# A change to a kernel

A Trainium2 kernel in raw Bass. Each change is traced through the code before it is run; then its result is given, and at the end why.

## The inputs

From the reference program:

~~~python
kernel_name = 'mk_recurrent_d1_jaxref_r8_f1a464'
_drawn_inputs = setup_inputs
def setup_inputs(seed: int=0):
    np.random.seed(seed)
    _w = jnp.asarray
    def _L0_attn_setup():
        import jax, jax.numpy as jnp
        import numpy as np
        HIDDEN = 256
        HEADS = 16
        HEAD_DIM = HIDDEN // HEADS
        NEG = -10000000000.0
        key = jax.random.key(seed)
        k1, k2, k3 = jax.random.split(key, 3)
        x = jax.random.normal(k1, (2, 256, HIDDEN), dtype=jnp.float32)
        w_qkv = jax.random.normal(k2, (HIDDEN, 3 * HIDDEN), dtype=jnp.float32) / np.sqrt(HIDDEN)
        w_out = jax.random.normal(k3, (HIDDEN, HIDDEN), dtype=jnp.float32) / np.sqrt(HIDDEN)
        return {'x': x, 'w_qkv': w_qkv, 'w_out': w_out}
    _L0_attn_in = _L0_attn_setup()
    def _L0_ffn_setup():
        import jax, jax.numpy as jnp
        import numpy as np
        N_BLOCKS = 6
        DIM = 256
        HIDDEN = 4 * DIM
        LN_EPS = 1e-05
        W_SCALE = 0.02
        def _block(x, w1, b1, w2, b2):
            h = jax.nn.gelu(jnp.einsum('bsd,hd->bsh', x, w1) + b1, approximate=False)
            return jnp.einsum('bsh,dh->bsd', h, w2) + b2 + x
        def _layernorm(x, g, b):
            mu = jnp.mean(x, axis=-1, keepdims=True)
            var = jnp.mean(jnp.square(x - mu), axis=-1, keepdims=True)
            return (x - mu) * jax.lax.rsqrt(var + LN_EPS) * g + b
        key = jax.random.key(seed)
        ks = jax.random.split(key, 4)
        x = jax.random.normal(ks[0], (4, 256, DIM), dtype=jnp.float32)
        W1 = jax.random.normal(ks[1], (N_BLOCKS, HIDDEN, DIM), dtype=jnp.float32) * W_SCALE
        B1 = jnp.zeros((N_BLOCKS, HIDDEN), dtype=jnp.float32)
        W2 = jax.random.normal(ks[2], (N_BLOCKS, DIM, HIDDEN), dtype=jnp.float32) * W_SCALE
        B2 = jnp.zeros((N_BLOCKS, DIM), dtype=jnp.float32)
        LN_G = jnp.ones((N_BLOCKS - 1, DIM), dtype=jnp.float32)
        LN_B = jnp.zeros((N_BLOCKS - 1, DIM), dtype=jnp.float32)
        return {'x': x, 'W1': W1, 'B1': B1, 'W2': W2, 'B2': B2, 'LN_G': LN_G, 'LN_B': LN_B}
    _L0_ffn_in = _L0_ffn_setup()
    _d = {'L0_attn_x': _L0_attn_in['x'], 'L0_attn_w_qkv': _L0_attn_in['w_qkv'], 'L0_attn_w_out': _L0_attn_in['w_out'], 'L0_ffn_W1': _L0_ffn_in['W1'], 'L0_ffn_B1': _L0_ffn_in['B1'], 'L0_ffn_W2': _L0_ffn_in['W2'], 'L0_ffn_B2': _L0_ffn_in['B2'], 'L0_ffn_LN_G': _L0_ffn_in['LN_G'], 'L0_ffn_LN_B': _L0_ffn_in['LN_B']}
    _x0 = _d['L0_attn_x']
    _d['L0_attn_x'] = jax.random.normal(jax.random.fold_in(jax.random.key(seed), 1), (4, 1024, 256), dtype=_x0.dtype)
    del _x0
    return _d
def setup_inputs(seed=0):
    import zlib
    import numpy as np
    out = dict(_drawn_inputs(seed))
    spreads = {'L0_ffn_B1': (0.0, 0.8),
     'L0_ffn_B2': (0.0, 0.363),
     'L0_ffn_LN_G': (1.0, 0.568),
     'L0_ffn_LN_B': (0.0, 0.443)}
    factors = {}
    for name, (base, spread) in spreads.items():
        noise = np.random.default_rng([zlib.crc32(name.encode()), seed]).standard_normal(out[name].shape)
        drawn = base * np.exp(spread * noise) if base else spread * noise
        out[name] = jnp.asarray(drawn.astype(out[name].dtype))
    for name, factor in factors.items():
        out[name] = (out[name] * factor).astype(out[name].dtype)
    return out
~~~

## The kernel

This version passes the check below. Parts that the changes do not touch are left out, as marked.

~~~python
from contextlib import ExitStack
import concourse.bass as bass
from concourse import mybir
F32 = mybir.dt.float32
F32R = mybir.dt.float32r
BF16 = mybir.dt.bfloat16
ALU = mybir.AluOpType
ACT = mybir.ActivationFunctionType
AX_X = mybir.AxisListType.X
P = 128
BATCH, SEQ, DIM = 4, 1024, 256
TOK = BATCH * SEQ
HEADS, HD = 16, 16
HALVES = DIM // P
GT = 512
TILES = GT // P
GROUPS = TOK // GT
PAIRS = GROUPS // 2
BLOCKS = 6
HID = 4 * DIM
CH = HID // P
EPS = 1e-5
HG = 4
QT = SEQ // P
BANK = 512
PARTS = 2
STACK = 3 * HD
ROWS = STACK + PARTS
# ... lines 29 to 35 stand in the diff
NEG = -1.0e30
class Bufs:
    def __init__(self, nc, ctx):
        self.nc, self.ctx = nc, ctx
    def sb(self, name, shape, dt=F32):
        return self.ctx.enter_context(self.nc.sbuf_tensor(name, shape, dt))
    def ps(self, name, shape, dt=F32):
        return self.ctx.enter_context(self.nc.psum_tensor(name, shape, dt))
    def sem(self, name):
        return self.ctx.enter_context(self.nc.semaphore(name))
def max_pieces():
    pieces = []
    for qt in range(QT):
        for half in range(1 + qt // HG):
            keys = min(P * (qt + 1) - BANK * half, BANK)
            columns = min(BANK // keys, PAIR)
            pieces += [(qt, half, c, columns, keys) for c in range(0, PAIR, columns)]
    return pieces
PIECES = max_pieces()
NP = len(PIECES)
TURN_AFTER = 4
STORES = 2 * PARTS * 16
def lay_out_stacks(sp, scratch, ones, n, laid):
    bt, hg = divmod(n, HG)
    for to, src, order in ((scratch["sq"], scratch["q"], (0, 0, 1)), (scratch["sk"], scratch["k"], (0, 1, 0))):
        for side in range(2):
            first = HG * HD * hg + PAIR * HD * side
            for r, part in enumerate(order):
                rows = src[first:first + PAIR * HD, part, SEQ * bt:SEQ * (bt + 1)].rearrange("(c d) n -> d c n", d=HD)
                sp.dma_start(to[n, SIDE * side + r * HD:SIDE * side + (r + 1) * HD, :, :], rows).then_inc(laid, 16)
    for side in range(2):
        to = scratch["sk"][n, SIDE * side + STACK:SIDE * side + ROWS, :, :].rearrange("a c (t q) -> a (c t) q", q=P)
        sp.dma_start(to, ones[:].broadcast_to([PARTS, PAIR * QT, P])).then_inc(laid, 16)
LAYING = 2 * 2 * 3 + 2
def load_stacks(sp, scratch, to_q, to_k, n, loaded):
    for to, src in ((to_q, scratch["sq"]), (to_k, scratch["sk"])):
        for side in range(2):
            rows = slice(SIDE * side, SIDE * side + ROWS)
# ... lines 74 to 81 stand in the diff
        s.q, s.k = stack_views(keep["mq"]), stack_views(keep["mk"])
        s.apart = None
        s.causal, s.ident = keep["causal"], keep["ident"]
        s.unused = b.sb("x_unused", [P, 2, 2, BANK], BF16)
        s.mx = [b.sb(f"x_mx{u}", [P, 2, HG, QT]) for u in range(2)]
        s.nm = b.sb("x_nm", [P, PARTS, HG * QT])
        s.nmt = b.sb("x_nmt", [PARTS * HG * QT, P])
        s.loaded = [b.sem(f"x_loaded{u}") for u in range(2)]
        s.done, s.maxed = b.sem("x_done"), b.sem("x_maxed")
        s.chain, s.nm_ready, s.stored = b.sem("x_chain"), b.sem("x_nm_ready"), b.sem("x_stored")
        s.visits = []
        for m in range(N_GROUPS):
            for p in range(NP):
                s.visits.append((m, p))
                if m and p == TURN_AFTER:
                    s.visits.append((m - 1, NP))
        s.visits.append((N_GROUPS - 1, NP))
        s.at = {visit: i for i, visit in enumerate(s.visits)}
    def of_side(s, m, side):
        return s.apart[m % 2] if side and m < AHEAD else s.q[m % 2]
    def load(s, sp, m):
        if m >= 2:
            sp.wait_ge(s.done, s.at[m - 2, NP - 1] + 1)
        for side in range(2):
            rows = slice(SIDE * side, SIDE * side + STACK)
            sp.dma_start(s.of_side(m, side)[rows, :, :].bitcast(F32), s.scratch["sq"][m, rows, :, :]).then_inc(s.loaded[m % 2], 16)
            sp.dma_start(s.k[m % 2][rows, :, :].bitcast(F32), s.scratch["sk"][m, rows, :, :]).then_inc(s.loaded[m % 2], 16)
    def store(s, sp, m):
        sp.wait_ge(s.maxed, 2 * s.at[m, NP] + 2)
        for part in range(PARTS):
            for side in range(2):
                first = part * HG * QT + side * PAIR * QT
                row = SIDE * side + STACK + part
                to = s.scratch["sq"][m, row:row + 1, :, :].rearrange("a c (t q) -> a (c t) q", q=P)
                sp.dma_start(to, s.nmt[first:first + PAIR * QT, :]).then_inc(s.stored, 16)
    def pe_visit(s, pe, s_ps, v, whole):
        m, p = s.visits[v]
        if p == NP:
            pe.wait_ge(s.nm_ready, m + 1)
            pe.wait_ge(s.maxed, 2 * v)
            s.nc.tensor.transpose(s_ps[0:PARTS * HG * QT, 0, 0:P], s.nm[:].rearrange("p a m -> p (a m)"), s.ident[:]).then_inc(s.done, 1)
            return
        if p == 0:
            pe.wait_ge(s.loaded[m % 2], LOADS * 16 * (m // 2 + 1))
        qt, half, first, columns, keys = PIECES[p]
        for c in range(columns):
            for side in range(2):
                if c == 0 and v:
                    pe.wait_ge(s.maxed, 2 * v - 1 + side)
                rows = slice(0, P) if whole else slice(SIDE * side, SIDE * side + STACK)
# ... lines 132 to 134 left out
    def dve_visit(s, dve, s_ps, v):
        m, p = s.visits[v]
        dve.wait_ge(s.done, v + 1)
        if p == NP:
            if m:
                dve.wait_ge(s.stored, STORES * m)
            s.nc.vector.tensor_copy(s.nmt[:], s_ps[0:PARTS * HG * QT, 0, 0:P]).then_inc(s.maxed, 2)
            return
        qt, half, first, columns, keys = PIECES[p]
        mx = s.mx[m % 2]
        if qt // HG != half:
            s.nc.vector.reduce_max(mx[:, half, first::PAIR, qt], s_ps[:, :, 0:keys], AX_X).then_inc(s.maxed, 2)
        else:
            for side in range(2):
                for c in range(columns):
                    h = PAIR * side + first + c
                    i = s.nc.vector.tensor_tensor_reduce(s.unused[:, v % 2, side, c * keys:(c + 1) * keys], s_ps[:, side, c * keys:(c + 1) * keys],
                                                         s.causal[:, BANK - keys:BANK], 1.0, NEG, ALU.add, ALU.max, mx[:, half, h:h + 1, qt])
# ... lines 153 to 155 left out
    def dve_negate(s, dve, m, step):
        mx, nc = s.mx[m % 2], s.nc
        flat = mx[:, 0, :, :].rearrange("p h t -> p (h t)")
        if step == 0:
            dve.wait_ge(s.maxed, 2 * s.at[m, NP - 1] + 2)
            nc.vector.tensor_tensor(mx[:, 0, :, QT // 2:QT], mx[:, 0, :, QT // 2:QT], mx[:, 1, :, QT // 2:QT], ALU.max).then_inc(s.chain, 1)
        elif step == 1:
# ... lines 163 to 167 left out
def weight_piece(sp, keep, w1t, w2t, i, g, loaded):
    w1v = w1t.rearrange("i (c p) h -> i p c h", p=P)
    sp.dma_start(keep["raw1"][g % 2][:], w1v[i][:, :, P * g:P * (g + 1)]).then_inc(loaded[g % 2], 16)
    sp.dma_start(keep["raw2"][g % 2][:], w2t[i, P * g:P * (g + 1), :]).then_inc(loaded[g % 2], 16)
def split_piece(nc, dve, keep, par, g, high, high_count):
    cols = slice(P * g, P * (g + 1))
    w1h, w1l, w2h, w2l = (keep[n][par] for n in ("w1h", "w1l", "w2h", "w2l"))
    raw1, raw2 = keep["raw1"][g % 2], keep["raw2"][g % 2]
    nc.vector.tensor_copy(w1h[:, :, cols], raw1[:])
    nc.vector.tensor_copy(w2h[:, g, :], raw2[:]).then_inc(high, 1)
# ... lines 178 to 185 stand in the diff
        w_raw = b.sb("p_w_raw", [P, HALVES, 3 * DIM])
# ... lines 187 to 195 stand in the diff
        rstd = [b.sb(f"p_rstd{u}", [P, TILES]) for u in range(2)]
        tr_ps = b.ps("p_tr_ps", [P, HALVES, GT])
        qk_ps = [b.ps(f"p_qk_ps{m}", [P, GT]) for m in range(4)]
# ... lines 199 to 212 stand in the diff
        block = ctx.enter_context(nc.Block())
        @block.sync
        def _(sp):
            xg = x.rearrange("(g j p) d -> g p j d", p=P, j=TILES)
            def load_x(g):
                sp.dma_start(xres[:, TILES * g:TILES * (g + 1), :], xg[g]).then_inc(x_loaded[g], 16)
            load_x(0)
            sp.dma_start(w_raw[:], wqkv.rearrange("(c p) n -> p c n", p=P)).then_inc(w_loaded, 16)
            load_x(1)
            for g in range(2):
# ... lines 223 to 245 stand in the diff
            nc.gpsimd.memset(keep["mhalf"][:], -0.5).then_inc(half_ready, 1)
            nc.gpsimd.memset(keep["causal"][:], 0.0).then_inc(half_ready, 1)
            nc.gpsimd.memset(keep["ones"][:], 1.0)
            pool.wait_ge(ident_ready, 1)
            nc.gpsimd.affine_select(out=ident[:], in_=ident[:], compare_op=ALU.not_equal, fill=1.0,
                                    base=0, pattern=[[-1, P]], channel_multiplier=1).then_inc(ident_ready, 1)
            pool.wait_ge(half_ready, 2)
            diagonal = keep["causal"][:, BANK - P:BANK]
# ... lines 254 to 260 stand in the diff
        @block.vector
        def _(dve):
            def statistics(g):
                u = g % 2
                dve.wait_ge(x_loaded[g], 16)
                for j in range(TILES):
                    i = nc.vector.bn_stats(stats[u][:, j, :], xres[:, TILES * g + j, :])
                i.then_inc(stats_done, 1)
                dve.wait_ge(stats_done, g + 1)
                for j in range(TILES):
# ... lines 271 to 273 left out
                nc.vector.tensor_scalar(var[u][:], mv[u][:, :, 1], EPS, None, ALU.add).then_inc(var_ready, 1)
            def norm(g):
                u = g % 2
                dve.wait_ge(rstd_ready, g + 1)
                for j in range(TILES):
                    i = nc.vector.tensor_scalar(xres[:, TILES * g + j, :], xres[:, TILES * g + j, :], mv[u][:, j, 0:1],
# ... lines 280 to 286 left out
            def split_low(g, m):
                to = part[g % 2][m]
# ... lines 289 to 299 left out
            for g in range(GROUPS):
                if g + 1 < GROUPS:
# ... lines 302 to 304 left out
                if g + 2 < GROUPS:
                    statistics(g + 2)
                if g + 1 < GROUPS:
# ... lines 308 to 313 left out
        def _(act):
            def high(g):
# ... lines 316 to 318 left out
                nc.scalar.activation(gth[g % 2][:], tr_ps[:], ACT.Copy).then_inc(high_done, 1)
            def part0(g, m):
                act.wait_ge(qk_done, 4 * g + m + 1)
                if g >= 2:
                    act.wait_ge(part_stored[g % 2][m], 16 * (g // 2))
                nc.scalar.activation(part[g % 2][m][:, 0, :], qk_ps[m][:], ACT.Copy,
                                     scale=0.25 if m < 2 else 1.0).then_inc(part0_done, 1)
            high(0)
            for g in range(GROUPS):
                part0(g, 0)
                part0(g, 1)
                if g + 1 < GROUPS:
                    high(g + 1)
                part0(g, 2)
# ... lines 333 to 342 stand in the diff
            def transpose(g):
                pe.wait_ge(normed, g + 1)
                if g:
                    pe.wait_ge(low_done, g)
                for c in range(HALVES):
                    for j in range(TILES):
                        i = nc.tensor.transpose(tr_ps[:, c, j * P:(j + 1) * P], xres[:, TILES * g + j, c * P:(c + 1) * P], ident[:])
# ... lines 350 to 352 left out
            for g in range(GROUPS):
                u = g % 2
                pe.wait_ge(low_done, g + 1)
                for m in range(4):
                    if m == 2 and g + 1 < GROUPS:
# ... lines 358 to 360 left out
                    cols = slice(P * m, P * m + P)
# ... lines 362 to 367 left out
                if g:
                    pe.wait_ge(v_copied, g)
                for j in range(TILES):
                    for c in range(HALVES):
                        for t, w in ((gth, wh), (gth, wl), (gtl, wh)):
                            first = c == 0 and t is gth and w is wh
                            i = nc.tensor.matmul(v_ps[:, j, :], t[u][:, c, j * P:(j + 1) * P],
                                                 w[:, c, 2 * DIM:3 * DIM], start=(first and j % 2 == 0),
                                                 stop=(c == HALVES - 1 and t is gtl), skip_group_check=True)
                i.then_inc(v_done, 1)
def mlp(nc, w1t, w2t, b1, b2, ln_g, ln_b, scratch, keep, search):
    xres, ident = keep["xres"], keep["ident"]
    sq, sk = stack_views(keep["sq"]), stack_views(keep["sk"])
    w1h, w1l, w2h, w2l = (keep[n] for n in ("w1h", "w1l", "w2h", "w2l"))
    SLOTS = BLOCKS * GROUPS
    CHUNKS = CH * SLOTS
    LAST = GROUPS * (BLOCKS - 1)
    NORMED = LAST
    with ExitStack() as ctx:
        b = Bufs(nc, ctx)
        b1s = [b.sb(f"m_b1s{u}", [P, CH]) for u in range(2)]
        b2s = [b.sb(f"m_b2s{u}", [P, 1, DIM]) for u in range(2)]
        lng = [b.sb(f"m_lng{u}", [P, 1, DIM]) for u in range(2)]
        lnb = [b.sb(f"m_lnb{u}", [P, 1, DIM]) for u in range(2)]
        xth = [b.sb(f"m_xth{u}", [P, HALVES, GT], F32R) for u in range(2)]
        xtl = [b.sb(f"m_xtl{u}", [P, HALVES, GT], F32R) for u in range(2)]
        hid = [b.sb(f"m_hid{k}", [P, GT]) for k in range(2)]
        hidh = [b.sb(f"m_hidh{k}", [P, GT], F32R) for k in range(4)]
        hidl = [b.sb(f"m_hidl{k}", [P, GT], F32R) for k in range(4)]
        stats = b.sb("m_stats", [P, TILES, 6])
        mv = b.sb("m_mv", [P, TILES, 2])
        var = b.sb("m_var", [P, TILES])
        rstd = b.sb("m_rstd", [P, TILES])
        h_ps = [b.ps(f"m_h_ps{k}", [P, GT]) for k in range(2)]
        y_ps = b.ps("m_y_ps", [P, TILES, DIM])
        tr_ps = b.ps("m_tr_ps", [P, HALVES, GT])
        s_ps = b.ps("m_s_ps", [P, 2, BANK])
        raw_loaded = [b.sem(f"m_raw_loaded{u}") for u in range(2)]
        bias_loaded = [b.sem(f"m_bias_loaded{u}") for u in range(2)]
        ln_loaded = [b.sem(f"m_ln_loaded{u}") for u in range(2)]
        w_high, w_split = b.sem("m_w_high"), b.sem("m_w_split")
        w1_done, gelu_done, low_done = b.sem("m_w1_done"), b.sem("m_gelu_done"), b.sem("m_low_done")
        w2_done, y_added, b2_added = b.sem("m_w2_done"), b.sem("m_y_added"), b.sem("m_b2_added")
        stats_done, mean_done, var_ready = b.sem("m_stats_done"), b.sem("m_mean_done"), b.sem("m_var_ready")
        rstd_ready, scaled, x_ready = b.sem("m_rstd_ready"), b.sem("m_scaled"), b.sem("m_x_ready")
# ... lines 413 to 422 stand in the diff
        @block.sync
        def _(sp):
            def load_bias(i):
                sp.dma_start(b1s[i % 2][:], b1[i]).then_inc(bias_loaded[i % 2], 16)
                sp.dma_start(b2s[i % 2][:, 0, :], b2[i:i + 1, :].broadcast_to([P, DIM])).then_inc(bias_loaded[i % 2], 16)
            def load_ln(i):
# ... lines 429 to 440 stand in the diff
                    sp.wait_ge(w_split, t - 1)
                if t < LAST:
                    weight_piece(sp, keep, w1t, w2t, i + 1, g, raw_loaded)
                if g == 1 and t < LAST:
                    if i >= 2:
                        sp.wait_ge(x_ready, GROUPS * (i - 1))
                    load_ln(i)
# ... lines 448 to 453 stand in the diff
                    sp.wait_ge(keep["laid"], N_GROUPS * LAYING * 16)
                for m in range(N_GROUPS):
                    if SLOT_OF.get(search.at[m, NP]) == t - 1:
                        search.store(sp, m)
# ... lines 458 to 474 stand in the diff
                i, g = divmod(t, GROUPS)
                xx = xres[:, TILES * g:TILES * (g + 1), :]
                if g == 0:
                    pool.wait_ge(bias_loaded[i % 2], 32 * (i // 2 + 1))
                pool.wait_ge(y_added, 2 * (t + 1))
                nc.gpsimd.tensor_tensor(xx, xx, b2s[i % 2][:].broadcast_to([P, TILES, DIM]), ALU.add).then_inc(b2_added, 1)
# ... lines 481 to 486 stand in the diff
            def high(t):
                act.wait_ge(transposed, t + 1)
                nc.scalar.activation(xth[t % 2][:], tr_ps[:], ACT.Copy).then_inc(xth_done, 1)
            high(0)
            for n in range(CHUNKS):
                t, k = divmod(n, CH)
                i, g = divmod(t, GROUPS)
# ... lines 494 to 502 left out
                if k == 3 and t + 1 < SLOTS:
                    high(t + 1)
        @block.vector
        def _(dve):
# ... lines 507 to 509 left out
            def add_y(t, half):
                dve.wait_ge(w2_done, 2 * (CH * t + CH - 1) + 1 + half)
                xx = xres[:, TILES * (t % GROUPS) + 2 * half:TILES * (t % GROUPS) + 2 * half + 2, :]
                nc.vector.tensor_tensor(xx, y_ps[:, 2 * half:2 * half + 2, :], xx, ALU.add).then_inc(y_added, 1)
            def epilogue(t, k):
                xx = xres[:, TILES * (t % GROUPS):TILES * (t % GROUPS) + TILES, :]
# ... lines 516 to 530 left out
                elif k == 4:
                    dve.wait_ge(mean_done, t + 1)
                    nc.vector.tensor_scalar(var[:], mv[:, :, 1], EPS, None, ALU.add).then_inc(var_ready, 1)
                elif k == 5:
                    par = t // GROUPS % 2
                    if t % GROUPS == 0:
                        dve.wait_ge(ln_loaded[par], 32 * (t // (2 * GROUPS) + 1))
# ... lines 538 to 566 left out
        def _(pe):
            def turn(t):
                if t >= GROUPS:
                    pe.wait_ge(x_ready, t - GROUPS + 1)
# ... lines 571 to 577 left out
            def up(n):
                t, k = divmod(n, CH)
                i, g = divmod(t, GROUPS)
                if k == 0:
                    pe.wait_ge(xtl_done, t + 1)
                    if g == 0 and i:
                        pe.wait_ge(w_split, GROUPS * i)
# ... lines 585 to 614 left out
def attention_steps():
    def part(kt, col=0):
# ... lines 617 to 622 left out
STEPS = attention_steps()
NS = len(STEPS)
FOURS = 3
NU = 2 * NS
LAST_STEP = [FOURS, NS - 1]
# ... lines 628 to 632 left out
def attend(nc, x, wout, scratch, keep, search):
    od = scratch["o"]
    ALL = NS * N_GROUPS
    VISITS = range(search.at[AHEAD, 0], len(search.visits))
    AT = {}
    for v in VISITS:
        AT.setdefault(NS * (N_GROUPS - 2) * (v - VISITS[0]) // len(VISITS), []).append(v)
    with ExitStack() as ctx:
        b = Bufs(nc, ctx)
        qs, ks = stack_views(keep["sq"]), stack_views(keep["sk"])
        va = keep["va"]
        prob = [b.sb(f"a_prob{u}", [P, HG, BANK]) for u in range(BUFS)]
        oout = [b.sb(f"a_oout{u}", [P, SEQ]) for u in range(2)]
# ... lines 646 to 648 left out
        st_done, exp_done, masked, av_done = b.sem("a_st_done"), b.sem("a_exp_done"), b.sem("a_masked"), b.sem("a_av_done")
        o_copied = b.sem("a_o_copied")
        o_stored = [b.sem(f"a_o_stored{u}") for u in range(2)]
        block = ctx.enter_context(nc.Block())
        @block.sync
        def _(sp):
            def store_o(n):
                bt, hg = divmod(n, HG)
                sp.wait_ge(o_copied, 2 * n + 2)
# ... lines 658 to 667 stand in the diff
                    m, p = search.visits[v]
                    if p == NP:
                        search.store(sp, m)
# ... lines 671 to 693 stand in the diff
        def _(pool):
            for at in range(ALL):
                n, step = divmod(at, NS)
                for i, col in enumerate(DIAGONALS[step]):
                    if i == 0:
                        pool.wait_ge(exp_done, NU * n + 2 * step + 2)
# ... lines 700 to 705 stand in the diff
            for at in range(ALL):
                n, step = divmod(at, NS)
                for u in range(2):
                    act.wait_ge(st_done, NU * n + 2 * step + u + 1)
                    if u == 0 and at >= BUFS:
                        act.wait_ge(av_done, at - BUFS + 1)
                    by_side = prob[at % BUFS][:].rearrange("p (s c) n -> p s c n", s=2)
                    if step == FOURS:
                        to, scores = by_side[:, :, :, BANK // 2 * u:BANK // 2 * (u + 1)], st_ps[u][:].rearrange("p s (c n) -> p s c n", c=PAIR)
# ... lines 715 to 718 left out
        def _(dve):
            def copy_o(n, half):
                dve.wait_ge(av_done, NS * n + LAST_STEP[half] + 1)
# ... lines 722 to 724 left out
            for at in range(ALL + LATE + 1):
                for half in range(2):
                    n, left = divmod(at - LATE - LAST_STEP[half], NS)
                    if left == 0 and 0 <= n < N_GROUPS:
                        copy_o(n, half)
                for v in AT.get(at, ()):
                    search.dve_visit(dve, s_ps, v)
                    if v == VISITS[-2]:
                        for step in range(3):
                            search.dve_negate(dve, N_GROUPS - 1, step)
        @block.tensor
        def _(pe):
            def scores(n, step, u):
                U = NU * n + 2 * step + u
# ... lines 739 to 742 left out
                four = step == FOURS
                for _, kt, lo, hi, col in STEPS[step][u:u + 1] if four else STEPS[step]:
                    for c in range(PAIR) if four else (u,):
                        for side in range(2):
                            rows = slice(SIDE * side, SIDE * side + ROWS)
                            first = BANK // 2 * c if four else col
                            i = nc.tensor.matmul(st_ps[u][:, side, first:first + hi - lo], ks[n % 2][rows, c, kt * P:(kt + 1) * P],
                                                 qs[n % 2][rows, c, lo:hi], start=True, stop=True)
                i.then_inc(st_done, 1)
            def values(at):
                n, step = divmod(at, NS)
                if DIAGONALS[step]:
                    pe.wait_ge(masked, SELECTS * n + sum(len(d) for d in DIAGONALS[:step + 1]))
# ... lines 756 to 762 stand in the diff
                    last = LAST_KEYS[half]
                    for j in range(HG):
                        i = nc.tensor.matmul(o_ps[half][2 * HD * j:2 * HD * (j + 1), lo - BANK * half:hi - BANK * half], va[n % 2][:, kt, j, :],
                                             prob[at % BUFS][:, j, col:col + hi - lo], start=(kt == 0), stop=(kt == last), skip_group_check=True)
                i.then_inc(av_done, 1)
            for at in range(ALL + LATE + 1):
                n, step = divmod(at, NS)
                if at < ALL:
                    scores(n, step, 0)
                if 0 <= at - LATE < ALL:
                    values(at - LATE)
                if at < ALL:
# ... lines 775 to 783 stand in the diff
    R = HD + 1
    with ExitStack() as ctx:
        b = Bufs(nc, ctx)
        wo_raw, w_loaded = keep["wo"], keep["wo_loaded"]
        ot, loaded = keep["ot"], keep["ot_loaded"]
        woh = b.sb("c_woh", [P, HALVES, DIM], F32R)
        wol = b.sb("c_wol", [P, HALVES, DIM], F32R)
        gate = [b.sb(f"c_gate{s}", [P, DIM]) for s in range(S)]
        inv = [b.sb(f"c_inv{s}", [P, HEADS, 1]) for s in range(S)]
        on = [b.sb(f"c_on{s}", [P, HEADS, HD]) for s in range(S)]
        onh = [b.sb(f"c_onh{s}", [P, HALVES, P], F32R) for s in range(S)]
        onl = [b.sb(f"c_onl{s}", [P, HALVES, P], F32R) for s in range(S)]
        res = [keep["va"][c // 2][:, QT // 2 * (c % 2):QT // 2 * (c % 2 + 1), :, :].rearrange("p t h d -> p (t h d)").rearrange("p (t n) -> p t n", t=2)
               for c in range(S // 2)]
        t_ps = [b.ps(f"c_t_ps{u}", [P, HEADS, R]) for u in range(2)]
        b_ps = [b.ps(f"c_b_ps{u}", [P, HALVES, P]) for u in range(2)]
        s_ps = [b.ps(f"c_s_ps{u}", [P, DIM]) for u in range(2)]
        w_high, w_split = b.sem("c_w_high"), b.sem("c_w_split")
        heads_done, inv_done, divided, back_done = b.sem("c_heads_done"), b.sem("c_inv_done"), b.sem("c_divided"), b.sem("c_back_done")
        high_done, low_done, proj_done = b.sem("c_high_done"), b.sem("c_low_done"), b.sem("c_proj_done")
        gated, mixed, added = b.sem("c_gated"), b.sem("c_mixed"), b.sem("c_added")
        stored = [b.sem(f"c_stored{c}") for c in range(S // 2)]
        block = ctx.enter_context(nc.Block())
        def steps(eng, lags, body):
            deepest = max(lags)
            def step(q, r):
# ... lines 810 to 815 left out
            for r in range(S):
                step(0, r)
            with eng.Fori(1, N // S) as q:
                for r in range(S):
                    step(q, r)
            for r in range(deepest):
                step(N // S, r)
        @block.sync
        def _(sp):
            def body(k, i, s, nth):
# ... lines 826 to 832 stand in the diff
            steps(sp, (0, S - 1), body)
            for c in range(S // 2):
                sp.wait_ge(stored[c], 16 * (N // S + 1))
        @block.gpsimd
        def _(pool):
            pool.sem_inc(added, S)
            def body(k, i, s, nth):
# ... lines 840 to 846 stand in the diff
            act.preload_act_table(ACT.Silu)
            for c in range(S // 2):
                act.sem_inc(stored[c], 16)
            def body(k, i, s, nth):
                if k == 0:
                    act.wait_ge(mixed, i + 1)
                    nc.scalar.activation(gate[s][:], keep["xres"][:, bass.ds(i, 1), :].squeeze(1), ACT.Silu).then_inc(gated, 1)
                else:
                    act.wait_ge(back_done, i + 1)
                    act.wait_ge(proj_done, i + 1)
                    nc.scalar.activation(onh[s][:], b_ps[s % 2][:], ACT.Copy).then_inc(high_done, 1)
            steps(act, (0, 1), body)
        @block.vector
        def _(dve):
# ... lines 861 to 867 left out
            def body(k, i, s, nth):
                if k == 0:
                    dve.wait_ge(heads_done, i + 1)
                    nc.vector.reciprocal(inv[s][:], t_ps[s % 2][:, :, HD:HD + 1]).then_inc(inv_done, 1)
                    dve.wait_ge(inv_done, i + 1)
                    nc.vector.tensor_tensor(on[s][:], t_ps[s % 2][:, :, 0:HD], inv[s][:].broadcast_to([P, HEADS, HD]),
# ... lines 874 to 877 left out
                else:
                    dve.wait_ge(proj_done, i + S + 1)
                    dve.wait_ge(gated, i + 1)
                    dve.wait_ge(stored[s // 2], 16 * nth)
# ... lines 882 to 884 left out
        def _(pe):
            pe.sem_inc(proj_done, S)
            pe.wait_ge(w_split, 1)
# ... lines 888 to 894 stand in the diff
                                                ident[0:HG * R, 0:HG * R])
                    n.then_inc(heads_done, 1)
                elif k == 1:
                    pe.wait_ge(divided, i + 3)
                    pe.wait_ge(low_done, i + 1)
                    for c in range(HALVES):
                        n = nc.tensor.transpose(b_ps[u][:, c, :], on[s][:, c * P // HD:(c + 1) * P // HD, :].rearrange("p h d -> p (h d)"), ident[:])
# ... lines 902 to 909 left out
                    n.then_inc(proj_done, 1)
            steps(pe, (0, 1, 2), body)
def gated_block(nc, x, wqkv, wout, w1t, b1, w2t, b2, ln_g, ln_b, out):
# ... lines 913 to 925 stand in the diff
            "ones": b.sb("ones", [PARTS, 1, P]),
# ... lines 927 to 936 stand in the diff
            b = Bufs(nc, inner)
            keep |= {
                "w1h": [shared[0][:].rearrange("p (c n) -> p c n", c=HALVES), b.sb("w1h1", [P, HALVES, HID], F32R)],
                "w1l": [shared[1][:].rearrange("p (c n) -> p c n", c=HALVES), b.sb("w1l1", [P, HALVES, HID], F32R)],
                "w2h": [shared[2][:].rearrange("p (c n) -> p c n", c=CH), b.sb("w2h1", [P, CH, DIM], F32R)],
                "w2l": [shared[3][:].rearrange("p (c n) -> p c n", c=CH), b.sb("w2l1", [P, CH, DIM], F32R)],
                "raw1": [b.sb(f"raw1{u}", [P, HALVES, P]) for u in range(2)],
# ... lines 944 to 960 stand in the diff
    from concourse.bass_utils import run_bass_kernel_spmd
    nc = bacc.Bacc("TRN2", target_bir_lowering=False, num_devices=1)
    arrays = {
        "x": np.asarray(L0_attn_x).reshape(TOK, DIM),
# ... lines 965 to 967 left out
        "b1": np.asarray(L0_ffn_B1).reshape(BLOCKS, CH, P).transpose(0, 2, 1),
# ... lines 969 to 974 left out
    args = [nc.dram_tensor(k, v.shape, mybir.dt.from_np(v.dtype), kind="ExternalInput").ap() for k, v in arrays.items()]
    out = nc.dram_tensor("out", [TOK, DIM], F32, kind="ExternalOutput").ap()
    gated_block(nc, *args, out)
    r = run_bass_kernel_spmd(nc, [arrays], core_ids=[0])
    return r.results[0]["out"].reshape(BATCH, SEQ, DIM)
~~~

## The check

Each version is built for the chip and then run in the instruction-level simulator with its race detector on. The run must end, and the outputs must be finite and agree with the reference within bounds. A version can fail by a data race, a semaphore race, a deadlock, NaN or inf, wrong values, a read of memory that it has not written, or a refusal by the build. The simulator fills memory that was never written with NaN and refuses most reads of bytes that still belong to an earlier tile.

## Change 1, to the kernel above

~~~diff
--- before.py
+++ after.py
@@ -29,7 +29,7 @@
 SIDE = P // 2
 PAIR = 2
 N_GROUPS = BATCH * HG
-AHEAD = 10
+AHEAD = 11
 LOADS = 4
 OUT_DMAS = HG
 OT = 4
@@ -74,8 +74,13 @@
             sp.dma_start(to[rows, :, :].bitcast(F32), src[n, rows, :, :]).then_inc(loaded, 16)
 def stack_views(tensors):
     return [t[:].rearrange("p (c n) -> p c n", n=SEQ) for t in tensors]
-def load_values(sp, scratch, keep, n):
-    sp.dma_start(keep["va"][n % 2][:], scratch["v"][n].rearrange("p t (h d) -> p t h d", h=HG)).then_inc(keep["v_loaded"][n % 2], 16)
+def load_values(sp, scratch, keep, bt):
+    sp.dma_start(keep["vb"][(AHEAD + bt) % 2], scratch["v"][bt]).then_inc(keep["v_loaded"][bt % 2], 16)
+def augment(nc, pool, keep, n):
+    bt, hg = divmod(n, HG)
+    pool.wait_ge(keep["v_loaded"][bt % 2], 16 * (bt // 2 + 1))
+    values = keep["vb"][(AHEAD + bt) % 2][:, :, HG * HD * hg:HG * HD * (hg + 1)].rearrange("p t (h d) -> p t h d", d=HD)
+    nc.gpsimd.tensor_copy(keep["va"][n % 2][:, :, :, 0:HD], values).then_inc(keep["v_ready"], 1)
 class MaxSearch:
     def __init__(s, nc, b, scratch, keep):
         s.nc, s.scratch = nc, scratch
@@ -178,8 +183,13 @@
     dve.wait_ge(high, high_count)
     nc.vector.tensor_tensor(w1l[:, :, cols], raw1[:], w1h[:, :, cols].bitcast(F32), ALU.subtract)
     return nc.vector.tensor_tensor(w2l[:, g, :], raw2[:], w2h[:, g, :].bitcast(F32), ALU.subtract)
+def part_tile(keep, u, m):
+    v = m % 2
+    return keep["mq" if m < 2 else "mk"][u][:, PARTS * GT * v:PARTS * GT * (v + 1)].rearrange("p (a n) -> p a n", a=PARTS)
+def store_part(sp, scratch, keep, g, m):
+    rows = scratch["q" if m < 2 else "k"][P * (m % 2):P * (m % 2) + P]
+    sp.dma_start(rows[:, :, GT * g:GT * (g + 1)], part_tile(keep, g % 2, m).bitcast(F32)).then_inc(keep["part_stored"][g % 2][m], 16)
 def project(nc, x, wqkv, w1t, w2t, scratch, keep):
-    qd, kd, vd = scratch["q"], scratch["k"], scratch["v"]
     xres, ident = keep["xres"], keep["ident"]
     with ExitStack() as ctx:
         b = Bufs(nc, ctx)
@@ -187,9 +197,8 @@
         wh, wl = (keep[n][1][:, :, 0:3 * DIM] for n in ("w1h", "w1l"))
         gth = [b.sb(f"p_gth{u}", [P, HALVES, GT], F32R) for u in range(2)]
         gtl = [b.sb(f"p_gtl{u}", [P, HALVES, GT], F32R) for u in range(2)]
-        part = [[keep[n][u][:, PARTS * GT * v:PARTS * GT * (v + 1)].rearrange("p (a n) -> p a n", a=PARTS)
-                 for n in ("mq", "mk") for v in range(2)] for u in range(2)]
-        vout = [b.sb(f"p_vout{u}", [P, TILES, HEADS, 2 * HD]) for u in range(2)]
+        part = [[part_tile(keep, u, m) for m in range(4)] for u in range(2)]
+        vout = [b.sb(f"p_vout{u}", [P, TILES, DIM]) for u in range(2)]
         stats = [b.sb(f"p_stats{u}", [P, TILES, 6]) for u in range(2)]
         mv = [b.sb(f"p_mv{u}", [P, TILES, 2]) for u in range(2)]
         var = [b.sb(f"p_var{u}", [P, TILES]) for u in range(2)]
@@ -199,14 +208,13 @@
         v_ps = b.ps("p_v_ps", [P, TILES, DIM])
         w_loaded, w_high, w_split = b.sem("p_w_loaded"), b.sem("p_w_high"), b.sem("p_w_split")
         x_loaded = [b.sem(f"p_x_loaded{g}") for g in range(GROUPS)]
-        ones_ready = b.sem("p_ones_ready")
         stats_done, mean_done, var_ready = b.sem("p_stats_done"), b.sem("p_mean_done"), b.sem("p_var_ready")
         rstd_ready, normed = b.sem("p_rstd_ready"), b.sem("p_normed")
         transposed, high_done, low_done = b.sem("p_transposed"), b.sem("p_high_done"), b.sem("p_low_done")
         qk_done, part0_done, part1_done = b.sem("p_qk_done"), b.sem("p_part0_done"), b.sem("p_part1_done")
-        part_stored = [[b.sem(f"p_part_stored{u}{m}") for m in range(4)] for u in range(2)]
+        part_stored = keep["part_stored"]
+        v_stored = [b.sem(f"p_v_stored{u}") for u in range(2)]
         v_done, v_copied = b.sem("p_v_done"), b.sem("p_v_copied")
-        v_stored = [b.sem(f"p_v_stored{u}") for u in range(2)]
         ident_ready, half_ready = b.sem("p_ident_ready"), b.sem("p_half_ready")
         piece_loaded = [b.sem(f"p_piece_loaded{u}") for u in range(2)]
         piece_high, piece_split = b.sem("p_piece_high"), b.sem("p_piece_split")
@@ -223,23 +231,22 @@
                 weight_piece(sp, keep, w1t, w2t, 0, g, piece_loaded)
             for g in range(2, GROUPS):
                 load_x(g)
-            for g in range(GROUPS):
+            def store_values(g):
+                first = TILES * (g % 2)
+                sp.dma_start(scratch["v"][g // 2, :, first:first + TILES, :], vout[g % 2][:]).then_inc(v_stored[g % 2], 16)
+            for g in range(GROUPS - 1):
                 for m in range(4):
                     sp.wait_ge(part1_done, 4 * g + m + 1)
-                    rows = (qd if m < 2 else kd)[P * (m % 2):P * (m % 2) + P]
-                    sp.dma_start(rows[:, :, GT * g:GT * (g + 1)], part[g % 2][m].bitcast(F32)).then_inc(part_stored[g % 2][m], 16)
+                    store_part(sp, scratch, keep, g, m)
                 sp.wait_ge(v_copied, g + 1)
-                bt, first = g // 2, TILES * (g % 2)
-                for hg in range(HG):
-                    values = vout[g % 2][:, :, HG * hg:HG * (hg + 1), :].rearrange("p j h d -> p j (h d)")
-                    sp.dma_start(vd[HG * bt + hg, :, first:first + TILES, :], values).then_inc(v_stored[g % 2], 16)
+                store_values(g)
                 if g + 2 < GROUPS:
                     sp.wait_ge(piece_split, g + 1)
                     weight_piece(sp, keep, w1t, w2t, 0, g + 2, piece_loaded)
+            sp.wait_ge(v_copied, GROUPS)
+            store_values(GROUPS - 1)
             for u in range(2):
-                sp.wait_ge(v_stored[u], 16 * HG * PAIRS)
-                for m in range(4):
-                    sp.wait_ge(part_stored[u][m], 16 * PAIRS)
+                sp.wait_ge(v_stored[u], 16 * PAIRS)
         @block.gpsimd
         def _(pool):
             nc.gpsimd.memset(ident[:], 0.0).then_inc(ident_ready, 1)
@@ -254,7 +261,7 @@
             nc.gpsimd.affine_select(out=diagonal, in_=diagonal, compare_op=ALU.is_ge, fill=NEG,
                                     base=0, pattern=[[-1, P]], channel_multiplier=1).then_inc(half_ready, 1)
             for u in range(2):
-                nc.gpsimd.memset(vout[u][:, :, :, HD:2 * HD], 1.0).then_inc(ones_ready, 1)
+                nc.gpsimd.memset(keep["va"][u][:, :, :, HD:2 * HD], 1.0)
             for g in range(GROUPS):
                 pool.wait_ge(var_ready, g + 1)
                 nc.gpsimd.tensor_tensor(rstd[g % 2][:], var[g % 2][:], keep["mhalf"][:], ALU.pow).then_inc(rstd_ready, 1)
@@ -333,10 +340,8 @@
                 part0(g, 3)
                 act.wait_ge(v_done, g + 1)
                 if g >= 2:
-                    act.wait_ge(v_stored[g % 2], 16 * HG * (g // 2))
-                if g < 2:
-                    act.wait_ge(ones_ready, g + 1)
-                nc.scalar.activation(vout[g % 2][:, :, :, 0:HD], v_ps[:].rearrange("p j (h d) -> p j h d", d=HD), ACT.Copy).then_inc(v_copied, 1)
+                    act.wait_ge(v_stored[g % 2], 16 * (g // 2))
+                nc.scalar.activation(vout[g % 2][:], v_ps[:], ACT.Copy).then_inc(v_copied, 1)
         @block.tensor
         def _(pe):
             pe.wait_ge(ident_ready, 2)
@@ -413,10 +418,11 @@
         transposed, xth_done, xtl_done = b.sem("m_transposed"), b.sem("m_xth_done"), b.sem("m_xtl_done")
         cleared = b.sem("m_cleared")
         VISITS = search.at[AHEAD, 0]
+        FROM = 3
         AT = {}
         for v in range(VISITS):
-            slot, place = divmod(2 * v, 9)
-            AT.setdefault(CH * (1 + slot) + (1, 4, 4, 5, 5, 6, 6, 7, 7)[place], []).append(v)
+            n = 6 * (SLOTS - FROM) * v // VISITS
+            AT.setdefault(CH * (FROM + n // 6) + 1 + n % 6, []).append(v)
         SLOT_OF = {v: n // CH for n, visits in AT.items() for v in visits}
         assert max(SLOT_OF.values()) < SLOTS
         block = ctx.enter_context(nc.Block())
@@ -429,12 +435,10 @@
                 sp.dma_start(lng[i % 2][:, 0, :], ln_g[i:i + 1, :].broadcast_to([P, DIM])).then_inc(ln_loaded[i % 2], 16)
                 sp.dma_start(lnb[i % 2][:, 0, :], ln_b[i:i + 1, :].broadcast_to([P, DIM])).then_inc(ln_loaded[i % 2], 16)
             load_bias(0)
+            for m in range(4):
+                store_part(sp, scratch, keep, GROUPS - 1, m)
             for n in range(2):
                 lay_out_stacks(sp, scratch, keep["ones"], n, keep["laid"])
-            sp.wait_ge(keep["laid"], 2 * LAYING * 16)
-            sp.wait_ge(cleared, 6)
-            for m in range(2):
-                search.load(sp, m)
             for t in range(SLOTS + 1):
                 i, g = divmod(t, GROUPS)
                 if t >= 2 and t < LAST:
@@ -448,6 +452,14 @@
                     if i >= 1:
                         sp.wait_ge(b2_added, GROUPS * i)
                     load_bias(i + 1)
+                if t == 1:
+                    sp.wait_ge(keep["laid"], 3 * LAYING * 16)
+                    sp.wait_ge(cleared, 6)
+                    for m in range(2):
+                        search.load(sp, m)
+                if t + 2 == N_GROUPS - HG:
+                    for m in range(4):
+                        sp.wait_ge(keep["part_stored"][1][m], 16 * PAIRS)
                 if t + 2 < N_GROUPS:
                     lay_out_stacks(sp, scratch, keep["ones"], t + 2, keep["laid"])
                 if t == N_GROUPS:
@@ -458,17 +470,20 @@
                     if SLOT_OF.get(search.at[m, NP - 1]) == t - 1:
                         sp.wait_ge(keep["laid"], (min(t + 2, N_GROUPS - 1) + 1) * LAYING * 16)
                         search.load(sp, m + 2)
+                        if m == AHEAD - 2:
+                            load_values(sp, scratch, keep, 0)
                 if t == LAST + 2:
                     sp.wait_ge(w2_done, 2 * CH * LAST)
                     for n in range(2):
                         sp.wait_ge(search.stored, STORES * (n + 1))
                         load_stacks(sp, scratch, sq[n], sk[n], n, keep["qk_loaded"][n])
-                        load_values(sp, scratch, keep, n)
             for n in range(2):
                 sp.wait_ge(keep["qk_loaded"][n], LOADS * 16)
-                sp.wait_ge(keep["v_loaded"][n], 16)
         @block.gpsimd
         def _(pool):
+            for u in range(2):
+                for m in range(4):
+                    pool.wait_ge(keep["part_stored"][u][m], 16 * PAIRS)
             for stack in (*search.q, *search.apart, *search.k):
                 nc.gpsimd.memset(stack.bitcast(F32), 0.0).then_inc(cleared, 1)
             for t in range(SLOTS):
@@ -481,6 +496,8 @@
                 if t < NORMED:
                     pool.wait_ge(var_ready, t + 1)
                     nc.gpsimd.tensor_tensor(rstd[:], var[:], keep["mhalf"][:], ALU.pow).then_inc(rstd_ready, 1)
+            for n in range(2):
+                augment(nc, pool, keep, n)
         @block.scalar
         def _(act):
             act.preload_act_table(ACT.Gelu)
@@ -658,10 +675,7 @@
                 for j in range(HG):
                     sp.dma_start(od[hg, j, :, SEQ * bt:SEQ * (bt + 1)],
                                  oout[n % 2][2 * HD * j:2 * HD * j + HD + 1, :]).then_inc(o_stored[n % 2], 16)
-            def load_rows(n):
-                tokens = slice(TOK // N_GROUPS * n, TOK // N_GROUPS * (n + 1))
-                tiles = slice(QT // HG * n, QT // HG * (n + 1))
-                sp.dma_start(keep["x"][:, tiles, :], x[tokens, :].rearrange("(t p) d -> p t d", p=P)).then_inc(keep["rows_loaded"], 16)
+            load_values(sp, scratch, keep, 1)
             for at in range(ALL):
                 n, step = divmod(at, NS)
                 for v in AT.get(at - 1, ()):
@@ -671,23 +685,22 @@
                     if p == NP - 1 and m + 2 < N_GROUPS:
                         search.load(sp, m + 2)
                 if step == 0:
-                    load_rows(n)
                     if n and n + 1 < N_GROUPS:
                         sp.wait_ge(st_done, NU * n)
                         sp.wait_ge(search.stored, STORES * (n + 2))
                         load_stacks(sp, scratch, qs[(n + 1) % 2], ks[(n + 1) % 2], n + 1, keep["qk_loaded"][(n + 1) % 2])
                 if step == 3 and n:
-                    sp.wait_ge(av_done, NS * n)
-                    if n + 1 < N_GROUPS:
-                        load_values(sp, scratch, keep, n + 1)
                     store_o(n - 1)
+                    bt = n // HG + 1
+                    if n % HG == 0 and 2 <= bt < BATCH:
+                        sp.wait_ge(keep["v_ready"], n)
+                        load_values(sp, scratch, keep, bt)
             for u in range(2):
                 sp.wait_ge(o_stored[u], 16 * OUT_DMAS * (HG // 2))
             sp.dma_start(keep["wo"][:], wout.rearrange("(c p) n -> p c n", p=P)).then_inc(keep["wo_loaded"], 16)
             for c in range(OT):
-                load_pair(sp, od, keep, 2 * c, c)
+                load_pair(sp, x, od, keep, 2 * c, c)
             store_o(N_GROUPS - 1)
-            sp.wait_ge(keep["rows_loaded"], 16 * N_GROUPS)
             for u in range(2):
                 sp.wait_ge(o_stored[u], 16 * OUT_DMAS * (N_GROUPS // 2))
         @block.gpsimd
@@ -700,6 +713,9 @@
                     diag = prob[at % BUFS][:, :, col:col + P]
                     nc.gpsimd.affine_select(out=diag, in_=diag, compare_op=ALU.is_ge, fill=0.0, base=0,
                                             pattern=[[0, HG], [1, P]], channel_multiplier=-1).then_inc(masked, 1)
+                if step == 5 and n and n + 1 < N_GROUPS:
+                    pool.wait_ge(av_done, NS * n)
+                    augment(nc, pool, keep, n + 1)
         @block.scalar
         def _(act):
             act.preload_act_table(ACT.Exp)
@@ -756,7 +772,7 @@
                 else:
                     pe.wait_ge(exp_done, NU * n + 2 * step + 2)
                 if step == 0:
-                    pe.wait_ge(keep["v_loaded"][n % 2], 16 * (n // 2 + 1))
+                    pe.wait_ge(keep["v_ready"], n + 1)
                 for half, kt, lo, hi, col in STEPS[step]:
                     if kt == 0 and n:
                         pe.wait_ge(o_copied, 2 * n + half - 1)
@@ -775,9 +791,10 @@
                     scores(n, step, 1)
                 for v in AT.get(at, ()):
                     search.pe_visit(pe, s_ps, v, False)
-def load_pair(sp, od, keep, i, c):
+def load_pair(sp, x, od, keep, i, c):
     sp.dma_start(keep["ot"][c][:], od[:, :, :, bass.ds(P * i, 2 * P)].rearrange("h j r n -> (j r) h n")).then_inc(keep["ot_loaded"][c], 16)
-def combine(nc, out, scratch, keep):
+    sp.dma_start(keep["xt"][c][:], x[bass.ds(P * i, 2 * P), :].rearrange("(t p) d -> p t d", p=P)).then_inc(keep["ot_loaded"][c], 16)
+def combine(nc, x, out, scratch, keep):
     od, ident = scratch["o"], keep["ident"]
     N = TOK // P
     S = 2 * OT
@@ -826,7 +843,7 @@
                 c = s // 2
                 if k == 0 and s % 2 == 0 and not (isinstance(i, int) and i < S):
                     sp.wait_ge(added, i + 2)
-                    load_pair(sp, od, keep, i, c)
+                    load_pair(sp, x, od, keep, i, c)
                 if k == 1 and s % 2 == 1:
                     sp.wait_ge(added, i + S + 1)
                     sp.dma_start(out[bass.ds(P * i - P, 2 * P), :].rearrange("(t p) d -> p t d", p=P), res[c]).then_inc(stored[c], 16)
@@ -840,7 +857,7 @@
                 pool.wait_ge(mixed, i + S + 1)
                 c, t = s // 2, s % 2
                 nc.gpsimd.tensor_tensor(res[c][:, t, :], res[c][:, t, :],
-                                        keep["x"][:, bass.ds(i, 1), :].squeeze(1), ALU.add).then_inc(added, 1)
+                                        keep["xt"][c][:, t, :], ALU.add).then_inc(added, 1)
             steps(pool, (0,), body)
         @block.scalar
         def _(act):
@@ -888,7 +905,7 @@
             def body(k, i, s, nth):
                 u = s % 2
                 if k == 0:
-                    pe.wait_ge(loaded[s // 2], 16 * nth)
+                    pe.wait_ge(loaded[s // 2], 32 * nth)
                     pe.wait_ge(divided, i + 1)
                     for h in range(HG):
                         n = nc.tensor.transpose(t_ps[u][:, h * HG:(h + 1) * HG, :], ot[s // 2][:, h, s % 2 * P:(s % 2 + 1) * P],
@@ -913,13 +930,14 @@
     scratch = {
         "q": nc.dram_tensor("q_parts", [DIM, PARTS, TOK], F32, kind="Internal").ap(),
         "k": nc.dram_tensor("k_parts", [DIM, PARTS, TOK], F32, kind="Internal").ap(),
-        "v": nc.dram_tensor("values", [N_GROUPS, P, QT, HG * 2 * HD], F32, kind="Internal").ap(),
+        "v": nc.dram_tensor("values", [BATCH, P, QT, DIM], F32, kind="Internal").ap(),
         "sq": nc.dram_tensor("q_stacks", [N_GROUPS, P, PAIR, SEQ], F32, kind="Internal").ap(),
         "sk": nc.dram_tensor("k_stacks", [N_GROUPS, P, PAIR, SEQ], F32, kind="Internal").ap(),
         "o": nc.dram_tensor("attention_t", [HG, HG, HD + 1, TOK], F32, kind="Internal").ap(),
     }
     with ExitStack() as ctx:
         b = Bufs(nc, ctx)
+        apart = [b.sb(f"apart{u}", [P, PAIR * SEQ], F32R) for u in range(2)]
         shared = [b.sb(f"shared{n}", [P, HALVES * HID], F32R) for n in range(4)]
         keep = {
             "ident": b.sb("ident", [P, P]), "mhalf": b.sb("mhalf", [P, TILES]), "causal": b.sb("causal", [P, BANK]),
@@ -927,10 +945,12 @@
             "sq": shared[0:2], "sk": shared[2:4],
             "mq": [b.sb(f"mq{u}", [P, PAIR * SEQ], F32R) for u in range(2)],
             "mk": [b.sb(f"mk{u}", [P, PAIR * SEQ], F32R) for u in range(2)],
+            "vb": [v[:].rearrange("p (t n) -> p t n", n=DIM).bitcast(F32) for v in apart],
             "va": [b.sb(f"va{u}", [P, QT, HG, 2 * HD]) for u in range(2)],
             "xres": b.sb("xres", [P, TOK // P, DIM]),
             "qk_loaded": [b.sem(f"qk_loaded{u}") for u in range(2)], "ones_loaded": b.sem("ones_loaded"),
-            "v_loaded": [b.sem(f"v_loaded{u}") for u in range(2)], "laid": b.sem("laid"),
+            "v_loaded": [b.sem(f"v_loaded{u}") for u in range(2)], "laid": b.sem("laid"), "v_ready": b.sem("v_ready"),
+            "part_stored": [[b.sem(f"part_stored{u}{m}") for m in range(4)] for u in range(2)],
         }
         search = MaxSearch(nc, b, scratch, keep)
         with ExitStack() as inner:
@@ -944,17 +964,17 @@
                 "raw2": [b.sb(f"raw2{u}", [P, DIM]) for u in range(2)],
             }
             project(nc, x, wqkv, w1t, w2t, scratch, keep)
-            search.apart = stack_views([b.sb(f"x_apart{u}", [P, PAIR * SEQ], F32R) for u in range(2)])
+            search.apart = stack_views(apart)
             mlp(nc, w1t, w2t, b1, b2, ln_g, ln_b, scratch, keep, search)
         b = Bufs(nc, ctx)
-        keep |= {"x": b.sb("x_rows", [P, TOK // P, DIM]), "rows_loaded": b.sem("rows_loaded")}
         keep |= {
             "wo": b.sb("wo_raw", [P, HALVES, DIM]), "wo_loaded": b.sem("wo_loaded"),
             "ot": [b.sb(f"ot{c}", [HG * (HD + 1), HG, 2 * P]) for c in range(OT)],
+            "xt": [b.sb(f"xt{c}", [P, 2, DIM]) for c in range(OT)],
             "ot_loaded": [b.sem(f"ot_loaded{c}") for c in range(OT)],
         }
         attend(nc, x, wout, scratch, keep, search)
-        combine(nc, out, scratch, keep)
+        combine(nc, x, out, scratch, keep)
 def kernel(L0_attn_x, L0_attn_w_qkv, L0_attn_w_out, L0_ffn_W1, L0_ffn_B1, L0_ffn_W2, L0_ffn_B2, L0_ffn_LN_G, L0_ffn_LN_B):
     import numpy as np
     import concourse.bacc as bacc
~~~

### Trace

1. The diff in order.
 - `AHEAD` 10→11: groups searched inside `mlp`.
 - `load_values` loads a batch into `vb`; new `augment` copies 16-column heads into `va` and raises `v_ready`.
 - `part_tile`/`store_part` replace the inline part stores; `part_stored` moves to `keep`.
 - `project`: `vout` becomes [P,4,256]; value stores are one DMA per g; the g=7 part stores and the end waits on `part_stored` leave; ones go into `va`.
 - `mlp`: visits are spread from slot 3; g=7 part stores come first; loads of groups 0 and 1 move to t==1; `load_values(0)` at m==9; the pool waits on `part_stored` and ends with `augment(0)` and `augment(1)`.
 - `attend`: `load_rows` is dropped; `load_values(1..3)` and `augment(n+1)` are added; PE waits on `v_ready`.
 - `combine`: `xt` tiles arrive with `ot`; PE waits `32 * nth`.
 - Allocation: `apart` moves to the outer context, `x_rows` leaves, `xt` enters, and scratch `v` is reshaped.

2. Part stores. Could `lay_out_stacks` read `q`/`k` DRAM before it is stored? Groups 0..11 need g=0..5. ACT in `project` runs `act.wait_ge(part_stored[g % 2][m], 16 * (g // 2))`: g=6 waits for 48 on u=0 (g=0,2,4), and g=7 waits for 48 on u=1 (g=1,3,5). These finish before the block ends, so groups 0..11 are safe.

3. Groups 12..15 need g=6 and g=7. At t=10 SP waits only on `part_stored[1]`, which leaves g=6 suspect. The pool, however, waits for 64 on both u before the memsets, and SP runs `sp.wait_ge(cleared, 6)` at t==1. Two `q`, two `apart` and two `k` memsets give exactly 6. Hence g=6 is ordered before t=10 through the pool.

4. Does g=7's store race the zeroing of `mq[1]`/`mk[1]`? The same pool waits precede every memset. SP issues these stores before any wait of its own in the block, so there is no cycle. Part 1 of g=7 is no longer awaited by SP in `project`; the block boundary separates its writer from the read in `mlp`, as it does for `xres`. The g=7 stores write columns 3584..4095, while the first layouts read 0..1023.

5. `laid` at t==1. Groups 0 and 1 are laid before the loop and group 2 at t=0, so 3 × 14 × 16 = 672 is all that has been issued. A partial count cannot meet the wait. The Trainium skill's DMA page says only the full count means that all data has landed, and here the full count is awaited. The first visit is in slot 3, and PE also waits on `loaded`.

6. `apart` reused as `vb`. Batch 0 goes to `vb[(11+0)%2]`, which is `apart[1]`. Its last search user is m=9, and `search.load(sp, 11)` waits `done >= at[9, NP-1] + 1` just before `load_values(0)`. Batch 1 goes to `apart[0]`, last read by m=10. All of that group's score visits lie below `at[11,0]`, hence in `mlp`, and the load is in `attend`. Groups 11 and later use `s.q` for both sides. No overlap.

7. Batches 2 and 3. At n=4, bt=2 targets `vb[1]` after `v_ready >= 4`, so copies 0..3 are finished. At n=8, bt=3 targets `vb[0]` after `v_ready >= 8`. At n=12 bt is 4 and nothing loads. `augment(8)` waits `v_loaded[0] >= 32` and `augment(12)` waits `v_loaded[1] >= 32`; each semaphore has one DMA outstanding.

8. `va` overwritten early? `augment(n+1)` follows `pool.wait_ge(av_done, NS * n)`, so group n-1, the former user of that buffer, is finished. PE's wait `v_ready >= n+1` covers the new data. Can this deadlock? The pool at (n, 5) has already masked every earlier step, and the values up to index NS·n-1 need no later mask. The score area is 4608 columns over 512-column steps, so NS is about 9 and step 5 exists.

9. Columns 16..31 of `va`, under the new writer: the pool memset in `project` fills them with 1.0, `augment` writes only `0:HD`, and PE reads them two blocks later. The copy is SBUF to SBUF on GpSimd, [P,8,4,16] on both sides and fp32. DRAM `v` is indexed [g//2, p, 4·(g%2)+j, dim], which is key 128t+p.

10. `vout`: ACT waits `v_stored >= 16 * (g // 2)` for reuse, and the end waits for 64, which is four stores per u. The `ones_ready` wait leaves together with the memset that it ordered.

11. Visit spread. NP is 1+1+2+2+3+3+4+4 = 20 and VISITS is 11·20+10 = 230. n = 270·v//230: v=0 gives slot 3, k=1; v=115 gives n=135, slot 25, k=4; v=229 gives n=268, slot 47, k=5. The assert holds, and no two visits share a place. The load for m=10 comes at t=48, which `range(SLOTS + 1)` includes. The turn of m=10 falls to `attend`, whose loop calls `search.store`.

12. Could visits at k=2 and k=3, new places, close a cycle with the epilogue? PE at one place waits for DVE at the previous one; adjacent and doubled places 4,4,5,5 existed before. The order of epilogue and down-projection at k=2 and 3 is in left-out lines, so no cycle can be shown.

13. `combine`. `load_pair` issues two DMAs, 32 per pair, and PE waits `32 * nth`. The pool reads `xt[c]` after `mixed`, which follows `proj_done`, which follows PE's wait. The reload for i=8 waits `added >= 10`; with the initial 8 that means the adds of tiles 0 and 1, both readers of `xt[0]`, are done. Tokens P·i..P·i+255 as (t p) match t = s%2.

14. Space. `mlp` already held the 16 KiB of apart tensors, so its total is unchanged. `project` gains 16 KiB and loses 8 KiB of `vout`, near 195 KiB against roughly 208. `attend` gains 16 + 8 and loses 32. All fit.

15. Weighing: every changed buffer has a closing wait. The riskiest new access is the batch load into `apart[1]` while searching goes on, closed by the `done` wait in `search.load(sp, 11)`. Remaining doubt is in the unseen epilogue order of step 12. The forecast is a pass.

Verdict before the run: it passes the check (chance of passing: 82 in 100).

### Result

The version passed the check. It also gave the right result on a Trainium2 chip.

## Why change 1 passed

A near version failed with a semaphore race:

~~~text
SemaphoreRace: SP (I-1185) waits for semaphore $105 laid >= 448, which can be met by SP (I-1134) (incremented it to 16), SP (I-1135) (incremented it to 32), SP (I-1136) (incremented it to 48), SP (I-1137) (incremented it to 64), SP (I-1138) (incremented it to 80), SP (I-1139) (incremented it to 96), SP (I-1140) (incremented it to 112), SP (I-1141) (incremented it to 128), SP (I-1142) (incremented it to 144), SP (I-1143) (incremented it to 160), SP (I-1144) (incremented it to 176), SP (I-1145) (incremented it to 192), SP (I-1146) (incremented it to 208), SP (I-1147) (incremented it to 224), SP (I-1148) (incremented it to 240), SP (I-1149) (incremented it to 256), SP (I-1150) (incremented it t [cut]
~~~

From that version to this one:

~~~diff
--- before.py
+++ after.py
@@ -454,5 +454,5 @@
                     load_bias(i + 1)
                 if t == 1:
-                    sp.wait_ge(keep["laid"], 2 * LAYING * 16)
+                    sp.wait_ge(keep["laid"], 3 * LAYING * 16)
                     sp.wait_ge(cleared, 6)
                     for m in range(2):
~~~

The easiest place to break is the move of the first stack loads into the loop. `LAYING = 2 * 2 * 3 + 2` is 14, so one group raises `laid` by 14 × 16 = 224. Two groups are laid before the loop. Trip t=0 then lays group 2 through `lay_out_stacks(sp, scratch, keep["ones"], t + 2, keep["laid"])`, so 3 × 224 = 672 is issued before the `t == 1` wait. `sp.wait_ge(keep["laid"], 3 * LAYING * 16)` asks for all 672, and group 3 is laid only after it in the same trip.

The near version asked for `2 * LAYING * 16`, which is the message's `laid >= 448`. With 672 in flight, increments of group 2 can fill the count while a DMA of group 0 or 1 has not landed, so `search.load` could read scratch rows too early. The checker lists many increments that can meet the wait. In the kernel before the change, 448 was safe because the wait stood before the loop, with two groups issued.

The rule comes from the message and from the Trainium skill's DMA page: completion is not FIFO per issuing engine, and a count shared by DMAs in flight can fill early. No chip run of the near version is shown.

The trace in hindsight. Step 5 decided it: it counts three groups issued, 3 × 14 × 16 = 672, and requires the full count. That is the line the near version broke.

One statement is loose and one is false. Step 11's "The load for m=10 comes at t=48" holds only if m is the loop's `m`, not the group loaded. Group 10 is loaded when m=8: `search.at[8, NP - 1]` is 187, 270·187//230 is 219, slot 39, so t=40. At t=48 the loop's m=10 loads group 12. Step 12 is false in saying that "doubled places 4,4,5,5 existed before": with `divmod(2 * v, 9)` one slot takes the even entries of the tuple, places 1, 4, 5, 6, 7, and the next slot the odd entries, 4, 5, 6, 7, so no two visits shared a place.

Step 12 left the epilogue order open on left-out lines; the run settles that no deadlock or race arose there. Step 8's "NS is about 9" is an estimate, since the steps are left out. Step 15 named the `apart[1]` load as the riskiest access; the near version failed at the `laid` wait instead.

To carry over. When a wait on a DMA semaphore moves past further DMAs that raise the same semaphore, recount every increment issued before it and check that the wait asks for the whole sum, unless the increments left out are ordered after those that it counts.
